# Three-pass matrix product helper on the tensor engine: the pass over the low part of the moving operand issued as two row-tiled halves of the contraction

A Trainium2 kernel in raw Bass, reviewed for correctness before it was run.

## The reference

~~~python
import numpy as np
import jax
import jax.numpy as jnp
def _softmax(x, axis=-1):
    return jax.nn.softmax(x, axis=axis)
def _gelu(x):
    return jax.nn.gelu(x, approximate=True)
def _silu(x):
    return jax.nn.silu(x)
def _sigmoid(x):
    return jax.nn.sigmoid(x)
def _layernorm(x, axis=-1, eps=1e-05):
    m = jnp.mean(x, axis=axis, keepdims=True)
    v = jnp.var(x, axis=axis, keepdims=True)
    return (x - m) / jnp.sqrt(v + eps)
def _scatter_add(tgt, idx, src, axis=0):
    return tgt.at[idx].add(src)
def _segment_sum(src, seg, n):
    return jax.ops.segment_sum(src, seg, n)
kernel_name = 'mk_adj_preln_d1_adj_r2_e95156'
def setup_inputs(seed: int=0):
    np.random.seed(seed)
    _w = jnp.asarray
    def _rec_inputs():
        import jax
        import jax.numpy as jnp
        _gk = jax.random.key(seed)
        x = -0.0005207 + 1.001 * jax.random.normal(jax.random.fold_in(_gk, 1), (4096, 128), jnp.float32)
        _w = (1.0 + jnp.arange(4096, dtype=jnp.float32)) ** (-0.5)
        _w = _w / _w.mean()
        _pij = jnp.clip(0.000488281 * _w[:, None] * _w[None, :], 0.0, 1.0)
        _a = jax.random.uniform(jax.random.fold_in(_gk, 2), (4096, 4096)) < _pij
        _a = jnp.logical_or(_a, jnp.eye(4096, dtype=bool))
        _af = _a.astype(jnp.float32)
        _af = _af * jax.random.uniform(jax.random.fold_in(_gk, 3), (4096, 4096), jnp.float32, 0.05, 1)
        adj = _af
        return (x, adj)
    x, adj = _rec_inputs()
    def _L0_gnn_setup():
        import jax, jax.numpy as jnp
        import numpy as np
        N = 4096
        D = 128
        L = 3
        def _cxin_conv(x, a, eps, W, b):
            ax = a @ x
            h = ax + (1.0 + eps[0]) * ax
            for i in range(L):
                h = jax.nn.relu(h @ W[i].T + b[i])
            return h
        key = jax.random.key(seed)
        ks = jax.random.split(key, 8)
        s = 1.0 / np.sqrt(D)
        return {'x1': jax.random.normal(ks[0], (N, D), jnp.float32), 'x2': jax.random.normal(ks[1], (N, D), jnp.float32), 'G1': jax.random.uniform(ks[2], (N, N), jnp.float32), 'G2': jax.random.uniform(ks[3], (N, N), jnp.float32), 'eps1': jnp.zeros((1,), jnp.float32), 'eps2': jnp.zeros((1,), jnp.float32), 'W1': jax.random.normal(ks[4], (L, D, D), jnp.float32) * s, 'b1': jnp.zeros((L, D), jnp.float32), 'W2': jax.random.normal(ks[5], (L, D, D), jnp.float32) * s, 'b2': jnp.zeros((L, D), jnp.float32), 'Wm': jax.random.normal(ks[6], (D, 2 * D), jnp.float32) * (1.0 / np.sqrt(2 * D)), 'bm': jnp.zeros((D,), jnp.float32)}
    _L0_gnn_all = _L0_gnn_setup()
    _L0_gnn_in = {k: v for k, v in _L0_gnn_all.items() if k in ('x2', 'eps1', 'eps2', 'W1', 'b1', 'W2', 'b2', 'Wm', 'bm')}
    del _L0_gnn_all
    return {'x': x, 'adj': adj, 'L0_gnn_x2': _L0_gnn_in['x2'], 'L0_gnn_eps1': _L0_gnn_in['eps1'], 'L0_gnn_eps2': _L0_gnn_in['eps2'], 'L0_gnn_W1': _L0_gnn_in['W1'], 'L0_gnn_b1': _L0_gnn_in['b1'], 'L0_gnn_W2': _L0_gnn_in['W2'], 'L0_gnn_b2': _L0_gnn_in['b2'], 'L0_gnn_Wm': _L0_gnn_in['Wm'], 'L0_gnn_bm': _L0_gnn_in['bm']}
def reference(x, adj, L0_gnn_x2, L0_gnn_eps1, L0_gnn_eps2, L0_gnn_W1, L0_gnn_b1, L0_gnn_W2, L0_gnn_b2, L0_gnn_Wm, L0_gnn_bm):
    import jax
    import jax.numpy as jnp
    def _L0_gnn_ref(x1, x2, G1, G2, eps1, eps2, W1, b1, W2, b2, Wm, bm):
        import jax, jax.numpy as jnp
        import numpy as np
        N = 4096
        D = 128
        L = 3
        def _cxin_conv(x, a, eps, W, b):
            ax = a @ x
            h = ax + (1.0 + eps[0]) * ax
            for i in range(L):
                h = jax.nn.relu(h @ W[i].T + b[i])
            return h
        out1 = _cxin_conv(x1, G1, eps1, W1, b1)
        out2 = _cxin_conv(x2, G2, eps2, W2, b2)
        merged = jnp.concatenate((out1, out2), axis=1)
        return merged @ Wm.T + bm
    h = jnp.maximum(_layernorm(x, axis=-1), 0.0)
    x = x + _L0_gnn_ref(h, L0_gnn_x2, adj, adj, L0_gnn_eps1, L0_gnn_eps2, L0_gnn_W1, L0_gnn_b1, L0_gnn_W2, L0_gnn_b2, L0_gnn_Wm, L0_gnn_bm)
    return x
_drawn_inputs = setup_inputs
def setup_inputs(seed=0):
    import zlib
    import numpy as np
    out = dict(_drawn_inputs(seed))
    spreads = {'L0_gnn_b1': (0.0, 0.1), 'L0_gnn_b2': (0.0, 0.1), 'L0_gnn_bm': (0.0, 0.1)}
    factors = {}
    for name, (base, spread) in spreads.items():
        noise = np.random.default_rng([zlib.crc32(name.encode()), seed]).standard_normal(out[name].shape)
        drawn = base * np.exp(spread * noise) if base else spread * noise
        out[name] = jnp.asarray(drawn.astype(out[name].dtype))
    for name, factor in factors.items():
        out[name] = (out[name] * factor).astype(out[name].dtype)
    return out
~~~

## The kernel before

This version passed the check below.

~~~python
from contextlib import ExitStack
import concourse.bass as bass
from concourse import mybir
def gnn_layer_kernel(nc, adj_tiles, adj_first, adj_second, x_tiles, x2_tiles, x_t, w_t, bias_t, eps, out_t):
    F32 = mybir.dt.float32
    F32R = mybir.dt.float32r
    ALU = mybir.AluOpType
    ACT = mybir.ActivationFunctionType
    UNITS_ALL, P, UNIT_COLS = adj_tiles.shape
    D = x_t.shape[0]
    N = x_t.shape[1]
    CW = 512
    JB = UNIT_COLS // CW
    CHUNKS = N // CW
    U = UNITS_ALL // CHUNKS
    BLOCKS = N // P
    LINE, OPERAND_AT = 512, 128
    RING = 4
    LAYERS = 3
    STEPS = LAYERS + 1
    MATS = 2 * LAYERS + 2
    LN_EPS = 1e-5
    BRANCH_ORDER = (1, 0)
    FIRST_BRANCH = BRANCH_ORDER[0]
    assert U % RING == 0 and U == 8
    PIECES = ((1, 1, 1, 1), (2, 2))
    X_SLOTS = 4
    WARM_UP = 12
    HALF = JB // 2
    OPENING = [(u, c) for u in range(U - 2) for c in range(2)]
    OPENING += [(u, c) for c in range(2) for u in (U - 2, U - 1)]
    USED_AFTER = [OPENING.index((U - 1, c)) + 1 for c in range(2)]
    TURN = 2
    LAYER_AFTER = {1: 0, 3: 1, 5: 2}
    MERGE_AFTER = 6
    OPERAND_AFTER = {1: 0, 3: 1, 5: 2, 7: 3}
    TURN_LAYER_AFTER = {0: (0, 2), 2: (1, 0), 3: (1, 1), 4: (1, 2)}
    TURN_MERGE_AFTER = {1: 0, 5: 1}
    TURN_OPERAND_AFTER = {3: (0, 2), 4: (0, 3), 5: (1, 0), 6: (1, 1), 7: (1, 2)}
    LAST = CHUNKS - 1
    LAST_LAYER_AFTER = {0: 0, 1: 1, 2: 2}
    LAST_MERGE_AFTER = 3
    LAST_OPERAND_AFTER = {1: 0, 3: 1, 4: 2, 5: 3}
    SPLIT_FROM = 4
    ACT_QUARTERS, DVE_QUARTERS = (0, 2), (1, 3)
    QUARTERS = 4
    QUARTER = CW // QUARTERS
    with ExitStack() as ctx:
        def sb(name, shape, dt=F32):
            return ctx.enter_context(nc.sbuf_tensor(name, shape, dt))
        def place(at, line):
            base = -(-nc.sbuf_base // 32) * 32
            if (at - base) % line:
                sb(f"gap{base}", [P, (at - base) % line // 4])
        def bank(name):
            return ctx.enter_context(nc.psum_tensor(name, [P, CW], F32))
        def sem(name):
            return ctx.enter_context(nc.semaphore(name))
        adj_raw = sb("adj_raw", [P, RING, UNIT_COLS])
        adj_hi = sb("adj_hi", [P, RING, UNIT_COLS], F32R)
        adj_lo = sb("adj_lo", [P, RING, UNIT_COLS], F32R)
        feat_hi = sb("feat_hi", [P, 2, BLOCKS, D], F32R)
        feat_lo = sb("feat_lo", [P, 2, BLOCKS, D], F32R)
        x_rows = sb("x_rows", [P, X_SLOTS, JB, D])
        x2_rows = sb("x2_rows", [P, X_SLOTS, JB, D])
        stats = sb("stats", [P, JB, 6])
        mean_var = sb("mean_var", [P, JB, 2])
        std = sb("std", [P, JB])
        rstd0 = sb("rstd0", [P, JB])
        newton = sb("newton", [P, JB])
        rstd = sb("rstd", [P, JB])
        shift = sb("shift", [P, JB])
        place(OPERAND_AT, LINE)
        w_raw = sb("w_raw", [P, MATS, D])
        w_hi = sb("w_hi", [P, MATS, D], F32R)
        w_lo = sb("w_lo", [P, MATS, D], F32R)
        bias = sb("bias", [P, MATS - 1])
        eps_sb = sb("eps_sb", [P, 2])
        ax_scale = sb("ax_scale", [P, 2])
        root_of_zero = sb("root_of_zero", [P, 1])
        zero = sb("zero", [P, 1])
        ln_eps = sb("ln_eps", [P, 1])
        place(OPERAND_AT, LINE)
        act_f = sb("act_f", [P, 2, CW])
        act_hi = sb("act_hi", [P, 2, CW], F32R)
        act_lo = sb("act_lo", [P, 2, CW], F32R)
        x_res = sb("x_res", [P, CW])
        y_sb = sb("y_sb", [P, CW])
        acc = [bank(f"acc{b}") for b in range(2)]
        hidden = [bank(f"hidden{b}") for b in range(2)]
        merged = bank("merged")
        second_acc = [bank(f"second_acc{b}") for b in range(2)]
        hidden_quarter = [hidden[0], second_acc[0], hidden[1], second_acc[1]]
        merged_pair = [merged, bank("merged_pair")]
        raw_loaded = [sem(f"raw_loaded{s}") for s in range(RING)]
        fine_loaded = [sem(f"fine_loaded{i}") for i in range(sum(len(p) - 1 for p in PIECES))]
        x_loaded = [sem(f"x_loaded{s}") for s in range(X_SLOTS)]
        x2_loaded = [sem(f"x2_loaded{s}") for s in range(X_SLOTS)]
        w_loaded = sem("w_loaded")
        bias_loaded = sem("bias_loaded")
        eps_loaded = sem("eps_loaded")
        res_loaded = sem("res_loaded")
        out_stored = sem("out_stored")
        hi_made = sem("hi_made")
        lo_made = sem("lo_made")
        fine_hi_made = sem("fine_hi_made")
        fine_lo_made = sem("fine_lo_made")
        constants_made = sem("constants_made")
        unit_used = sem("unit_used")
        raw_used = sem("raw_used")
        stats_step = sem("stats_step")
        var_made = sem("var_made")
        std_made = sem("std_made")
        rstd_made = sem("rstd_made")
        feat1_hi_made = sem("feat1_hi_made")
        relu_made = sem("relu_made")
        half_relu_made = sem("half_relu_made")
        half_feat1_made = sem("half_feat1_made")
        feat2_hi_made = sem("feat2_hi_made")
        feat1_lo_made = sem("feat1_lo_made")
        feat2_lo_made = sem("feat2_lo_made")
        w_hi_made = sem("w_hi_made")
        w_lo_made = sem("w_lo_made")
        scale_made = sem("scale_made")
        first_acc_done = sem("first_acc_done")
        hidden_done = [sem(f"hidden_done{b}") for b in range(2)]
        act_hi_made = [sem(f"act_hi_made{b}") for b in range(2)]
        act_f_made = [sem(f"act_f_made{b}") for b in range(2)]
        act_lo_made = [sem(f"act_lo_made{b}") for b in range(2)]
        merged_done = sem("merged_done")
        y_made = sem("y_made")
        quarter_f_made = [sem(f"quarter_f_made{q}") for q in range(QUARTERS)]
        quarter_done = [sem(f"quarter_done{q}") for q in range(QUARTERS)]
        pair_y_made = [sem(f"pair_y_made{p}") for p in range(2)]
        pair_stored = [sem(f"pair_stored{p}") for p in range(2)]
        def f32(ap):
            return ap.bitcast(F32)
        def piece(s, i):
            at = sum(PIECES[s][:i])
            return range(at, at + PIECES[s][i]), (None if i == len(PIECES[s]) - 1
                                                  else sum(len(p) - 1 for p in PIECES[:s]) + i)
        def piece_load(s, i):
            js, n = piece(s, i)
            cols = slice(js.start * CW, js.stop * CW)
            return adj_raw[:, s, cols], (adj_first, adj_second)[s][i], raw_loaded[s] if n is None else fine_loaded[n]
        def quarter(q):
            return slice(q * QUARTER, (q + 1) * QUARTER)
        def pair(p):
            return slice(2 * p * QUARTER, 2 * (p + 1) * QUARTER)
        first, late = BRANCH_ORDER
        block = ctx.enter_context(nc.Block())
        @block.sync
        def _(sp):
            def load_unit(c, u):
                sp.wait_ge(lo_made, c * U + (u + 1 - RING))
                sp.dma_start(adj_raw[:, u % RING, :], adj_tiles[c * U + u]).then_inc(raw_loaded[u % RING], 16)
            def load_x(u):
                if u >= X_SLOTS:
                    sp.wait_ge(feat1_lo_made, u + 1 - X_SLOTS)
                sp.dma_start(x_rows[:, u % X_SLOTS], x_tiles[u]).then_inc(x_loaded[u % X_SLOTS], 16)
            def load_x2(u):
                if u >= X_SLOTS:
                    sp.wait_ge(feat2_lo_made, u + 1 - X_SLOTS)
                sp.dma_start(x2_rows[:, u % X_SLOTS], x2_tiles[u]).then_inc(x2_loaded[u % X_SLOTS], 16)
            load_x(0)
            load_x2(0)
            for s, i in ((0, 2), (1, 0), (1, 1)):
                to, piece_of, done = piece_load(s, i)
                sp.dma_start(to, piece_of).then_inc(done, 16)
            for s, (u, c) in enumerate(OPENING):
                if s < len(PIECES):
                    continue
                if c == 0:
                    load_x2(u)
                    load_x(u)
                if s >= RING:
                    sp.wait_ge(lo_made, s + 1 - RING)
                    if s < RING + len(PIECES):
                        sp.wait_ge(raw_used, s + 1 - RING)
                sp.dma_start(adj_raw[:, s % RING, :], adj_tiles[c * U + u]).then_inc(raw_loaded[s % RING], 16)
                if s == len(OPENING) - 4:
                    sp.dma_start(w_raw[:, :, :], w_t).then_inc(w_loaded, 16)
                    sp.dma_start(bias[:, :], bias_t).then_inc(bias_loaded, 16)
                    sp.dma_start(eps_sb[:, :], eps.partition_broadcast(P)).then_inc(eps_loaded, 16)
            with sp.Fori(TURN, CHUNKS) as c:
                for u in range(U):
                    load_unit(c, u)
            sp.wait_ge(pair_y_made[0], 1)
            sp.dma_start(out_t[:, N - CW:N - 2 * QUARTER], y_sb[:, pair(0)]).then_inc(pair_stored[0], 16)
            sp.wait_ge(pair_stored[0], 16)
            sp.wait_ge(pair_stored[1], 16)
        @block.gpsimd
        def _(pool):
            pool.wait_ge(feat1_lo_made, U)
            pool.dma_start(x_res[:, :], x_t[:, 0:CW]).then_inc(res_loaded, 16)
            with pool.Fori(0, CHUNKS - 1) as c:
                pool.wait_ge(y_made, c + 1)
                pool.dma_start(out_t[:, bass.ds(c * CW, CW)], y_sb[:, :]).then_inc(out_stored, 16)
                pool.wait_ge(out_stored, 16 * (c + 1))
                pool.dma_start(x_res[:, :], x_t[:, bass.ds(c * CW + CW, CW)]).then_inc(res_loaded, 16)
            pool.wait_ge(out_stored, 16 * (CHUNKS - 1))
        @block.scalar
        def _(act):
            def high_of_unit(c, u):
                act.wait_ge(raw_loaded[u % RING], 16 * (c * (U // RING) + (u // RING + 1)))
                act.wait_ge(unit_used, c * U + (u + 1 - RING))
                nc.scalar.activation(adj_hi[:, u % RING, :], adj_raw[:, u % RING, :], ACT.Copy).then_inc(hi_made, 1)
            def source(m, k, b):
                if k > 0:
                    act.wait_ge(hidden_done[b], m * LAYERS + k)
                    return hidden[b], dict(func=ACT.Relu, bias=bias[:, b * LAYERS + k - 1:b * LAYERS + k])
                if b == FIRST_BRANCH:
                    act.wait_ge(first_acc_done, m + 1)
                else:
                    act.wait_ge(unit_used, USED_AFTER[m] if isinstance(m, int) and m < TURN else m * U + U)
                if isinstance(m, int) and m == 1:
                    act.wait_ge(merged_done, 1)
                return (second_acc if isinstance(m, int) and m == 1 else acc)[b], dict(func=ACT.Identity, scale=ax_scale[:, b:b + 1])
            def branch_operand(m, k, b):
                src, how = source(m, k, b)
                nc.scalar.activation(act_hi[:, b, :], src[:, :], **how).then_inc(act_hi_made[b], 1)
                nc.scalar.activation(act_f[:, b, :], src[:, :], **how).then_inc(act_f_made[b], 1)
            def operand(m, k):
                for b in BRANCH_ORDER:
                    branch_operand(m, k, b)
            def piece_high(s, i):
                js, n = piece(s, i)
                cols = slice(js.start * CW, js.stop * CW)
                act.wait_ge(raw_loaded[s] if n is None else fine_loaded[n], 16)
                nc.scalar.activation(adj_hi[:, s, cols], adj_raw[:, s, cols], ACT.Copy).then_inc(
                    hi_made if n is None else fine_hi_made, 1)
            def high_of_opening(s):
                act.wait_ge(raw_loaded[s % RING], 16 * (s // RING + 1))
                if s >= RING:
                    act.wait_ge(unit_used, s + 1 - RING)
                nc.scalar.activation(adj_hi[:, s % RING, :], adj_raw[:, s % RING, :], ACT.Copy).then_inc(hi_made, 1)
            def high_of_x2(u):
                act.wait_ge(x2_loaded[u % X_SLOTS], 16 * (u // X_SLOTS + 1))
                nc.scalar.activation(feat_hi[:, 1, u * JB:(u + 1) * JB, :], x2_rows[:, u % X_SLOTS],
                                     ACT.Copy).then_inc(feat2_hi_made, 1)
            def std_of_x(u):
                act.wait_ge(var_made, u + 1)
                nc.scalar.activation(std[:, :], mean_var[:, :, 1], ACT.Sqrt, bias=ln_eps[:, :]).then_inc(std_made, 1)
            def rectify_half(h, rectified, rounded):
                blocks = slice(h * HALF, (h + 1) * HALF)
                for j in range(blocks.start, blocks.stop):
                    xs = x_rows[:, 0, j, :]
                    last = nc.scalar.activation(xs, xs, ACT.Relu, bias=shift[:, j:j + 1], scale=rstd[:, j:j + 1])
                last.then_inc(rectified, 1)
                act.wait_ge(rectified, 1)
                nc.scalar.activation(feat_hi[:, 0, blocks, :], x_rows[:, 0, blocks, :], ACT.Copy).then_inc(rounded, 1)
            def rectify(u):
                act.wait_ge(rstd_made, u + 1)
                for j in range(JB):
                    xs = x_rows[:, u % X_SLOTS, j, :]
                    last = nc.scalar.activation(xs, xs, ACT.Relu, bias=shift[:, j:j + 1], scale=rstd[:, j:j + 1])
                last.then_inc(relu_made, 1)
                act.wait_ge(relu_made, u + 1)
                nc.scalar.activation(feat_hi[:, 0, u * JB:(u + 1) * JB, :], x_rows[:, u % X_SLOTS],
                                     ACT.Copy).then_inc(feat1_hi_made, 1)
            for i in (0, 1, 3):
                to, piece_of, done = piece_load(0, i)
                act.dma_start(to, piece_of).then_inc(done, 16)
            act.wait_ge(constants_made, 2)
            nc.scalar.activation(root_of_zero[:, :], zero[:, :], ACT.Sqrt)
            piece_high(0, 0)
            std_of_x(0)
            piece_high(0, 1)
            high_of_x2(0)
            act.wait_ge(rstd_made, 1)
            rectify_half(0, half_relu_made, half_feat1_made)
            piece_high(0, 2)
            piece_high(0, 3)
            rectify_half(1, relu_made, feat1_hi_made)
            piece_high(1, 0)
            piece_high(1, 1)
            high_of_x2(1)
            std_of_x(1)
            high_of_opening(2)
            high_of_opening(3)
            rectify(1)
            for u in range(2, U - 2):
                high_of_x2(u)
                std_of_x(u)
                high_of_opening(2 * u)
                high_of_opening(2 * u + 1)
                rectify(u)
            for u in (U - 2, U - 1):
                high_of_x2(u)
                std_of_x(u)
                high_of_opening(OPENING.index((u, 0)))
                rectify(u)
            for u in (U - 2, U - 1):
                high_of_opening(OPENING.index((u, 1)))
            act.wait_ge(w_loaded, 16)
            nc.scalar.activation(w_hi[:, :, :], w_raw[:, :, :], ACT.Copy).then_inc(w_hi_made, 1)
            act.wait_ge(bias_loaded, 16)
            act.wait_ge(scale_made, 1)
            branch_operand(0, 0, first)
            high_of_unit(TURN, 0)
            branch_operand(0, 0, late)
            high_of_unit(TURN, 1)
            operand(0, 1)
            for u in range(2, U):
                high_of_unit(TURN, u)
                if u in TURN_OPERAND_AFTER:
                    operand(*TURN_OPERAND_AFTER[u])
            operand(1, STEPS - 1)
            with act.Fori(TURN + 1, LAST) as c:
                for u in range(U):
                    high_of_unit(c, u)
                    if u in OPERAND_AFTER:
                        operand(c - 1, OPERAND_AFTER[u])
            for u in range(U):
                high_of_unit(LAST, u)
                if u in LAST_OPERAND_AFTER:
                    operand(LAST - 1, LAST_OPERAND_AFTER[u])
            for k in range(STEPS):
                branch_operand(LAST, k, first)
            act.wait_ge(unit_used, CHUNKS * U)
            for q in range(QUARTERS):
                nc.scalar.activation(act_f[:, late, quarter(q)], acc[late][:, quarter(q)], ACT.Identity,
                                     scale=ax_scale[:, late:late + 1]).then_inc(quarter_f_made[q], 1)
            for l in range(LAYERS):
                for q in ACT_QUARTERS:
                    act.wait_ge(quarter_done[q], l + 1)
                    nc.scalar.activation(act_f[:, late, quarter(q)], hidden_quarter[q][:, 0:QUARTER], ACT.Relu,
                                         bias=bias[:, late * LAYERS + l:late * LAYERS + l + 1]).then_inc(
                                             quarter_f_made[q], 1)
            act.wait_ge(pair_y_made[1], 1)
            act.dma_start(out_t[:, N - 2 * QUARTER:N], y_sb[:, pair(1)]).then_inc(pair_stored[1], 16)
            act.wait_ge(pair_stored[1], 16)
        @block.vector
        def _(dve):
            chain = [0]
            def step(ins):
                chain[0] += 1
                ins.then_inc(stats_step, 1)
                dve.wait_ge(stats_step, chain[0])
            def low_of_unit(c, u):
                dve.wait_ge(raw_loaded[u % RING], 16 * (c * (U // RING) + (u // RING + 1)))
                dve.wait_ge(hi_made, c * U + (u + 1))
                dve.wait_ge(unit_used, c * U + (u + 1 - RING))
                nc.vector.tensor_tensor(adj_lo[:, u % RING, :], adj_raw[:, u % RING, :], f32(adj_hi[:, u % RING, :]),
                                        ALU.subtract).then_inc(lo_made, 1)
            def low_of_branch(m, k, b):
                dve.wait_ge(act_hi_made[b], m * STEPS + (k + 1))
                dve.wait_ge(act_f_made[b], m * STEPS + (k + 1))
                nc.vector.tensor_tensor(act_lo[:, b, :], act_f[:, b, :], f32(act_hi[:, b, :]),
                                        ALU.subtract).then_inc(act_lo_made[b], 1)
            def low_of_operand(m, k):
                for b in BRANCH_ORDER:
                    low_of_branch(m, k, b)
            def result(m):
                dve.wait_ge(merged_done, m + 1)
                dve.wait_ge(res_loaded, 16 * (m + 1))
                nc.vector.scalar_tensor_tensor(y_sb[:, :], merged[:, :], bias[:, MATS - 2:MATS - 1], x_res[:, :],
                                               ALU.add, ALU.add).then_inc(y_made, 1)
            def variances(u):
                dve.wait_ge(x_loaded[u % X_SLOTS], 16 * (u // X_SLOTS + 1))
                for j in range(JB):
                    last = nc.vector.bn_stats(stats[:, j, :], x_rows[:, u % X_SLOTS, j, :])
                step(last)
                for j in range(JB):
                    last = nc.vector.bn_aggr(mean_var[:, j, :], stats[:, j, :])
                last.then_inc(var_made, 1)
            def scale_and_shift(u):
                r0, nt = rstd0[:, :], newton[:, :]
                dve.wait_ge(var_made, u + 1)
                dve.wait_ge(std_made, u + 1)
                step(nc.vector.reciprocal(r0, std[:, :]))
                step(nc.vector.scalar_tensor_tensor(nt, r0, -0.5, r0, ALU.mult, ALU.mult))
                step(nc.vector.scalar_tensor_tensor(nt, mean_var[:, :, 1], LN_EPS, nt, ALU.add, ALU.mult))
                step(nc.vector.scalar_tensor_tensor(rstd[:, :], nt, 1.5, r0, ALU.add, ALU.mult))
                nc.vector.scalar_tensor_tensor(shift[:, :], mean_var[:, :, 0], -1.0, rstd[:, :],
                                               ALU.mult, ALU.mult).then_inc(rstd_made, 1)
            def piece_low(s, i):
                js, n = piece(s, i)
                cols = slice(js.start * CW, js.stop * CW)
                if n is None:
                    dve.wait_ge(raw_loaded[s], 16)
                    dve.wait_ge(hi_made, s + 1)
                else:
                    dve.wait_ge(fine_loaded[n], 16)
                    dve.wait_ge(fine_hi_made, n + 1)
                nc.vector.tensor_tensor(adj_lo[:, s, cols], adj_raw[:, s, cols], f32(adj_hi[:, s, cols]),
                                        ALU.subtract).then_inc(lo_made if n is None else fine_lo_made, 1)
            def low_of_opening(s):
                dve.wait_ge(raw_loaded[s % RING], 16 * (s // RING + 1))
                dve.wait_ge(hi_made, s + 1)
                if s >= RING:
                    dve.wait_ge(unit_used, s + 1 - RING)
                nc.vector.tensor_tensor(adj_lo[:, s % RING, :], adj_raw[:, s % RING, :], f32(adj_hi[:, s % RING, :]),
                                        ALU.subtract).then_inc(lo_made, 1)
            def low_of_x2(u):
                rows = slice(u * JB, (u + 1) * JB)
                dve.wait_ge(x2_loaded[u % X_SLOTS], 16 * (u // X_SLOTS + 1))
                dve.wait_ge(feat2_hi_made, u + 1)
                nc.vector.tensor_tensor(feat_lo[:, 1, rows, :], x2_rows[:, u % X_SLOTS], f32(feat_hi[:, 1, rows, :]),
                                        ALU.subtract).then_inc(feat2_lo_made, 1)
            def low_of_x(u):
                rows = slice(u * JB, (u + 1) * JB)
                dve.wait_ge(feat1_hi_made, u + 1)
                dve.wait_ge(relu_made, u + 1)
                nc.vector.tensor_tensor(feat_lo[:, 0, rows, :], x_rows[:, u % X_SLOTS], f32(feat_hi[:, 0, rows, :]),
                                        ALU.subtract).then_inc(feat1_lo_made, 1)
            nc.vector.memset(zero[:, :], 0.0).then_inc(constants_made, 1)
            nc.vector.memset(ln_eps[:, :], LN_EPS).then_inc(constants_made, 1)
            variances(0)
            scale_and_shift(0)
            piece_low(0, 0)
            piece_low(0, 1)
            low_of_x2(0)
            piece_low(0, 2)
            piece_low(0, 3)
            variances(1)
            low_of_x(0)
            piece_low(1, 0)
            piece_low(1, 1)
            low_of_x2(1)
            scale_and_shift(1)
            low_of_opening(2)
            low_of_opening(3)
            low_of_x(1)
            for u in range(2, U - 2):
                variances(u)
                scale_and_shift(u)
                low_of_x2(u)
                low_of_opening(2 * u)
                low_of_opening(2 * u + 1)
                low_of_x(u)
            for u in (U - 2, U - 1):
                variances(u)
                scale_and_shift(u)
                low_of_x2(u)
                low_of_opening(OPENING.index((u, 0)))
                low_of_x(u)
            for u in (U - 2, U - 1):
                low_of_opening(OPENING.index((u, 1)))
            dve.wait_ge(w_hi_made, 1)
            nc.vector.tensor_tensor(w_lo[:, :, :], w_raw[:, :, :], f32(w_hi[:, :, :]),
                                    ALU.subtract).then_inc(w_lo_made, 1)
            dve.wait_ge(eps_loaded, 16)
            dve.wait_ge(bias_loaded, 16)
            nc.vector.tensor_scalar(ax_scale[:, :], eps_sb[:, :], 1.0, 1.0, ALU.add, ALU.add).then_inc(scale_made, 1)
            low_of_branch(0, 0, first)
            low_of_unit(TURN, 0)
            low_of_branch(0, 0, late)
            low_of_unit(TURN, 1)
            low_of_operand(0, 1)
            for u in range(2, U):
                low_of_unit(TURN, u)
                if u in TURN_OPERAND_AFTER:
                    if TURN_OPERAND_AFTER[u] == (1, 0):
                        result(0)
                    low_of_operand(*TURN_OPERAND_AFTER[u])
            low_of_operand(1, STEPS - 1)
            result(1)
            with dve.Fori(TURN + 1, LAST) as c:
                for u in range(U):
                    low_of_unit(c, u)
                    if u in OPERAND_AFTER:
                        low_of_operand(c - 1, OPERAND_AFTER[u])
                result(c - 1)
            for u in range(U):
                low_of_unit(LAST, u)
                if u in LAST_OPERAND_AFTER:
                    low_of_operand(LAST - 1, LAST_OPERAND_AFTER[u])
            result(LAST - 1)
            for k in range(STEPS):
                low_of_branch(LAST, k, first)
            for l in range(LAYERS):
                for q in DVE_QUARTERS:
                    dve.wait_ge(quarter_done[q], l + 1)
                    nc.vector.tensor_scalar(act_f[:, late, quarter(q)], hidden_quarter[q][:, 0:QUARTER],
                                            bias[:, late * LAYERS + l:late * LAYERS + l + 1], 0.0,
                                            ALU.add, ALU.max).then_inc(quarter_f_made[q], 1)
            dve.wait_ge(res_loaded, 16 * CHUNKS)
            for p in range(2):
                for q in (2 * p, 2 * p + 1):
                    dve.wait_ge(quarter_done[q], LAYERS + 1)
                nc.vector.scalar_tensor_tensor(y_sb[:, pair(p)], merged_pair[p][:, 0:2 * QUARTER],
                                               bias[:, MATS - 2:MATS - 1], x_res[:, pair(p)],
                                               ALU.add, ALU.add).then_inc(pair_y_made[p], 1)
        @block.tensor
        def _(pe):
            def product(out, lhs_hi, lhs_lo, rhs_hi, rhs_lo, start, stop, lo_ready):
                nc.tensor.matmul(out, lhs_lo, rhs_hi, start=start, stop=False)
                nc.tensor.matmul(out, lhs_hi, rhs_hi, start=False, stop=False)
                if lo_ready is not None:
                    pe.wait_ge(*lo_ready)
                return nc.tensor.matmul(out, lhs_hi, rhs_lo, start=False, stop=stop)
            def columns(u, j):
                return u % RING, slice(j * CW, (j + 1) * CW)
            def opening_bank(c, b):
                return (second_acc if c else acc)[b]
            def passes(out, s, b, passes_of, blocks=range(JB), start=False):
                u = OPENING[s][0]
                for k, (feat, adj) in enumerate(passes_of):
                    for j in blocks:
                        slot, cols = columns(s, j)
                        last = nc.tensor.matmul(out[:, :], feat[:, b, u * JB + j, :], adj[:, slot, cols],
                                                start=start and k == 0 and j == blocks[0], stop=False)
                return last
            def raw_aggregate(s, pieces):
                u, c = OPENING[s]
                out = opening_bank(c, first)
                pe.wait_ge(x2_loaded[u], 16)
                for i in pieces:
                    js, n = piece(s, i)
                    pe.wait_ge(raw_loaded[s] if n is None else fine_loaded[n], 16)
                    for j in js:
                        slot, cols = columns(s, j)
                        last = nc.tensor.matmul(out[:, :], x2_rows[:, u, j, :], adj_raw[:, slot, cols],
                                                start=(j == 0), stop=False)
                last.then_inc(raw_used, 1)
            def opening_of_first():
                out = opening_bank(0, late)
                pe.wait_ge(half_feat1_made, 1)
                pe.wait_ge(fine_hi_made, HALF)
                passes(out, 0, late, [(feat_hi, adj_hi)], range(HALF), start=True)
                pe.wait_ge(fine_lo_made, HALF)
                passes(out, 0, late, [(feat_hi, adj_lo)], range(HALF))
                pe.wait_ge(feat1_hi_made, 1)
                pe.wait_ge(hi_made, 1)
                passes(out, 0, late, [(feat_hi, adj_hi)], range(HALF, JB))
                pe.wait_ge(lo_made, 1)
                passes(out, 0, late, [(feat_hi, adj_lo)], range(HALF, JB))
                pe.wait_ge(feat1_lo_made, 1)
                signal(0, late, passes(out, 0, late, [(feat_lo, adj_hi)]))
            def opening_of_second():
                halves = range(HALF), range(HALF, JB)
                out = opening_bank(1, late)
                pe.wait_ge(fine_hi_made, len(PIECES[0]))
                passes(out, 1, late, [(feat_hi, adj_hi)], halves[0], start=True)
                pe.wait_ge(fine_lo_made, len(PIECES[0]))
                passes(out, 1, late, [(feat_hi, adj_lo)], halves[0])
                pe.wait_ge(hi_made, 2)
                passes(out, 1, late, [(feat_hi, adj_hi)], halves[1])
                passes(out, 1, late, [(feat_lo, adj_hi)])
                pe.wait_ge(lo_made, 2)
                passes(out, 1, late, [(feat_hi, adj_lo)], halves[1])
                pe.wait_ge(feat2_hi_made, 1)
                pe.wait_ge(feat2_lo_made, 1)
                signal(0, late, passes(opening_bank(1, first), 1, first,
                                       [(feat_hi, adj_hi), (feat_lo, adj_hi), (feat_hi, adj_lo)], halves[1]))
            def passes_aggregate(s, b):
                u, c = OPENING[s]
                out = opening_bank(c, b)
                pe.wait_ge(hi_made, s + 1)
                if b == first:
                    pe.wait_ge(feat2_hi_made, u + 1)
                    passes(out, s, b, [(feat_hi, adj_hi)])
                    pe.wait_ge(feat2_lo_made, u + 1)
                    passes(out, s, b, [(feat_lo, adj_hi)])
                    pe.wait_ge(lo_made, s + 1)
                    passes(out, s, b, [(feat_hi, adj_lo)])
                else:
                    pe.wait_ge(feat1_hi_made, u + 1)
                    pe.wait_ge(lo_made, s + 1)
                    passes(out, s, b, [(feat_hi, adj_hi), (feat_hi, adj_lo)])
                    pe.wait_ge(feat1_lo_made, u + 1)
                    signal(u, b, passes(out, s, b, [(feat_lo, adj_hi)]))
            def opening_aggregate(s, b):
                u, c = OPENING[s]
                out = opening_bank(c, b)
                pe.wait_ge(hi_made, s + 1)
                pe.wait_ge(feat2_hi_made if b else feat1_hi_made, u + 1)
                pe.wait_ge(feat2_lo_made if b else feat1_lo_made, u + 1)
                for j in range(JB):
                    slot, cols = columns(s, j)
                    last = product(out[:, :], feat_hi[:, b, u * JB + j, :], feat_lo[:, b, u * JB + j, :],
                                   adj_hi[:, slot, cols], adj_lo[:, slot, cols],
                                   start=False, stop=(u == U - 1 and j == JB - 1),
                                   lo_ready=(lo_made, s + 1) if j == 0 else None)
                signal(u, b, last)
            def aggregate(c, u, b):
                if u == 0:
                    pe.wait_ge(act_f_made[b], 1 if isinstance(c, int) and c == TURN else (c - 1) * STEPS + 1)
                pe.wait_ge(hi_made, c * U + (u + 1))
                for j in range(JB):
                    s, cols = columns(u, j)
                    last = product(acc[b][:, :], feat_hi[:, b, u * JB + j, :], feat_lo[:, b, u * JB + j, :],
                                   adj_hi[:, s, cols], adj_lo[:, s, cols],
                                   start=(u == 0 and j == 0), stop=(u == U - 1 and j == JB - 1),
                                   lo_ready=(lo_made, c * U + (u + 1)) if j == 0 else None)
                signal(u, b, last)
            def signal(u, b, last):
                if b != FIRST_BRANCH:
                    last.then_inc(unit_used, 1)
                elif u == U - 1:
                    last.then_inc(first_acc_done, 1)
            def branch_layer(m, l, b):
                w = b * LAYERS + l
                pe.wait_ge(act_hi_made[b], m * STEPS + (l + 1))
                pe.wait_ge(act_f_made[b], m * STEPS + (l + 1))
                product(hidden[b][:, :], w_hi[:, w, :], w_lo[:, w, :], act_hi[:, b, :], act_lo[:, b, :],
                        start=True, stop=True,
                        lo_ready=(act_lo_made[b], m * STEPS + (l + 1))).then_inc(hidden_done[b], 1)
            def layer(m, l):
                if isinstance(m, int) and m == 0 and l == 0:
                    pe.wait_ge(w_hi_made, 1)
                    pe.wait_ge(w_lo_made, 1)
                for b in BRANCH_ORDER:
                    branch_layer(m, l, b)
            def merge(m):
                for b in BRANCH_ORDER:
                    w = 2 * LAYERS + b
                    pe.wait_ge(act_hi_made[b], m * STEPS + STEPS)
                    last = product(merged[:, :], w_hi[:, w, :], w_lo[:, w, :], act_hi[:, b, :], act_lo[:, b, :],
                                   start=(b == BRANCH_ORDER[0]), stop=(b == BRANCH_ORDER[1]), lo_ready=(act_lo_made[b], m * STEPS + STEPS))
                last.then_inc(merged_done, 1)
            def last_merge_of_first():
                w, ready = 2 * LAYERS + first, LAST * STEPS + STEPS
                pe.wait_ge(act_hi_made[first], ready)
                for p in range(2):
                    product(merged_pair[p][:, 0:2 * QUARTER], w_hi[:, w, :], w_lo[:, w, :], act_hi[:, first, pair(p)],
                            act_lo[:, first, pair(p)], start=True, stop=False,
                            lo_ready=(act_lo_made[first], ready) if p == 0 else None)
            def quarter_layer(l, q):
                pe.wait_ge(quarter_f_made[q], l + 1)
                nc.tensor.matmul(hidden_quarter[q][:, 0:QUARTER], w_raw[:, late * LAYERS + l, :],
                                 act_f[:, late, quarter(q)], start=True, stop=True).then_inc(quarter_done[q], 1)
            def quarter_merge(q):
                pe.wait_ge(quarter_f_made[q], LAYERS + 1)
                at = (q % 2) * QUARTER
                nc.tensor.matmul(merged_pair[q // 2][:, at:at + QUARTER], w_raw[:, 2 * LAYERS + late, :],
                                 act_f[:, late, quarter(q)], start=False, stop=(q % 2 == 1)).then_inc(quarter_done[q], 1)
            ones = nc.const_aps.tensor(1.0, [P, CW], mybir.dt.bfloat16)
            for _ in range(WARM_UP):
                nc.tensor.matmul(merged[:, :], ones[:, 0:P], ones[:, :], start=True, stop=True)
            raw_aggregate(0, range(len(PIECES[0])))
            raw_aggregate(1, [0])
            opening_of_first()
            opening_of_second()
            for b in BRANCH_ORDER:
                for at in (2, 3):
                    passes_aggregate(at, b)
            for s in range(4, len(OPENING), 2):
                for b in BRANCH_ORDER:
                    for at in (s, s + 1):
                        opening_aggregate(at, b)
                    if s == len(OPENING) - 2:
                        layer(0, 0 if b == first else 1)
            for u in range(U):
                for b in BRANCH_ORDER:
                    aggregate(TURN, u, b)
                if u in TURN_LAYER_AFTER:
                    layer(*TURN_LAYER_AFTER[u])
                if u in TURN_MERGE_AFTER:
                    merge(TURN_MERGE_AFTER[u])
            with pe.Fori(TURN + 1, LAST) as c:
                for u in range(U):
                    for b in BRANCH_ORDER:
                        aggregate(c, u, b)
                    if u in LAYER_AFTER:
                        layer(c - 1, LAYER_AFTER[u])
                    if u == MERGE_AFTER:
                        merge(c - 1)
            for u in range(SPLIT_FROM):
                for b in BRANCH_ORDER:
                    aggregate(LAST, u, b)
                if u in LAST_LAYER_AFTER:
                    layer(LAST - 1, LAST_LAYER_AFTER[u])
                if u == LAST_MERGE_AFTER:
                    merge(LAST - 1)
            for u in range(SPLIT_FROM, U):
                aggregate(LAST, u, first)
            for u in range(SPLIT_FROM, U):
                aggregate(LAST, u, late)
                if u < U - 1:
                    branch_layer(LAST, u - SPLIT_FROM, first)
            last_merge_of_first()
            for l in range(LAYERS):
                for q in range(QUARTERS):
                    quarter_layer(l, q)
            for q in range(QUARTERS):
                quarter_merge(q)
def kernel(x, adj, L0_gnn_x2, L0_gnn_eps1, L0_gnn_eps2, L0_gnn_W1, L0_gnn_b1, L0_gnn_W2, L0_gnn_b2, L0_gnn_Wm,
           L0_gnn_bm):
    import numpy as np
    import concourse.bacc as bacc
    from concourse import mybir
    from concourse.bass_utils import run_bass_kernel_spmd
    P, CW, JB = 128, 512, 4
    x, adj, x2 = np.asarray(x), np.asarray(adj), np.asarray(L0_gnn_x2)
    n, d = x.shape
    units = n // (P * JB)
    def rows(a):
        return np.ascontiguousarray(a.reshape(units, JB, P, d).transpose(0, 2, 1, 3))
    adj_tiles = adj.reshape(n // CW, CW, units, JB, P).transpose(0, 2, 4, 3, 1)
    adj_units = adj_tiles.reshape(n // CW * units, P, JB, CW)
    ins = {
        "adj_first": adj_units[0].transpose(1, 0, 2),
        "adj_second": adj_units[units].reshape(P, 2, JB // 2 * CW).transpose(1, 0, 2),
        "adj_tiles": adj_tiles.reshape(n // CW * units, P, JB * CW),
        "x_tiles": rows(x),
        "x2_tiles": rows(x2),
        "x_t": x.T,
        "w_t": np.concatenate([np.asarray(L0_gnn_W1).transpose(2, 0, 1), np.asarray(L0_gnn_W2).transpose(2, 0, 1),
                               np.asarray(L0_gnn_Wm).reshape(d, 2, d).transpose(2, 1, 0)], axis=1),
        "bias_t": np.concatenate([np.asarray(L0_gnn_b1), np.asarray(L0_gnn_b2),
                                  np.asarray(L0_gnn_bm).reshape(1, d)]).T,
        "eps": np.concatenate([np.asarray(L0_gnn_eps1), np.asarray(L0_gnn_eps2)]),
    }
    ins = {k: np.ascontiguousarray(v) for k, v in ins.items()}
    nc = bacc.Bacc("TRN2", target_bir_lowering=False, num_devices=1)
    aps = {k: nc.dram_tensor(k, v.shape, mybir.dt.from_np(v.dtype), kind="ExternalInput").ap() for k, v in ins.items()}
    out_t = nc.dram_tensor("out_t", (d, n), mybir.dt.float32, kind="ExternalOutput").ap()
    gnn_layer_kernel(nc, out_t=out_t, **aps)
    r = run_bass_kernel_spmd(nc, [ins], core_ids=[0])
    return r.results[0]["out_t"].T
~~~

## The change

The helper `product` forms a float32-accurate product from float32r high and low parts in three accumulating passes. The change divides the last pass, high stationary against low moving, into two contractions of 64 partitions, each addressed to its own half of the array rows with `tile_position`. Both halves add into the accumulator that the first two passes opened. The second half carries the stop flag and is returned, so callers attach their semaphores to it as before.

~~~diff
--- before.py
+++ after.py
@@ -488,9 +488,10 @@
                 nc.tensor.matmul(out, lhs_lo, rhs_hi, start=start, stop=False)
                 nc.tensor.matmul(out, lhs_hi, rhs_hi, start=False, stop=False)
                 if lo_ready is not None:
                     pe.wait_ge(*lo_ready)
-                return nc.tensor.matmul(out, lhs_hi, rhs_lo, start=False, stop=stop)
+                nc.tensor.matmul(out, lhs_hi[0:64], rhs_lo[0:64], start=False, stop=False, tile_position=(0, 0))
+                return nc.tensor.matmul(out, lhs_hi[64:128], rhs_lo[64:128], start=False, stop=stop, tile_position=(64, 0))
             def columns(u, j):
                 return u % RING, slice(j * CW, (j + 1) * CW)
             def opening_bank(c, b):
                 return (second_acc if c else acc)[b]
~~~

## The check

The check is the build for the chip, then a run in the instruction-level simulator with its race detector on. The run must end, and the outputs must be finite and agree with the reference within bounds. The ways it can end:

A. it passes
B. a data race: two accesses to the same memory (SBUF, PSUM or DRAM) that nothing orders, a PSUM bank conflict among them
C. a semaphore race: a wait that different increments can meet, or an increment or clear that is not ordered with a wait and can change what the wait sees
D. deadlock or hang: instructions wait on each other for ever, whether the build finds the cycle, the simulator stops, or the run times out
E. NaN or inf turns up in an output or on the way
F. wrong values: finite, but they differ from the reference by more than the check allows
G. a read of memory that was never written or still holds another tile's data, or an access out of bounds
H. the build refuses the kernel: no space, an operand or instruction that the hardware rules do not allow, or a check of the builder such as low-precision accumulation
I. the chip stops the program with an error

## The review, before the run

**Where the change acts.** `product` serves `opening_aggregate`, `aggregate`, `branch_layer`, `merge` and `last_merge_of_first`. The opening's first four units use `passes` and `raw_aggregate`, so the new code first runs in `opening_aggregate(4, first)`. There `OPENING[4]` is (2, 0), the output is `acc[1]`, the stationary block is `feat_hi[:, 1, 8, :]` and the moving operand is `adj_lo[:, 0, 0:512]`.

**PSUM, the main risk.** The two new instructions are `matmul(out, lhs_hi[0:64], rhs_lo[0:64], ..., tile_position=(0, 0))` and the same on `[64:128]` at `(64, 0)`.
- Each has 128 stationary columns, so each writes all 128 partitions of `out`. That is four quadrants and 512 fp32 columns, or 256 in `last_merge_of_first`.
- The two use disjoint row groups of the array and the same PSUM bank. Nothing stands between them: `pe.wait_ge(*lo_ready)` comes before both, and the first carries no `then_inc`.
- The Trainium skill, "TensorE: Matmul & The Clock Gate", says that matmuls on different row tiles overlap, starting about 4 ns apart. Its packing recipe gives each row tile its own bank.
- The Trainium skill, "PSUM — Partial Sum Buffer", says that different row tiles may not access one bank at the same time and that software must keep them apart. Measured, such pairs raise a collision error from four fp32 columns per matmul.
- In-order start and completion does not separate them, because the 512-column streams overlap almost entirely.

The old full-array pass used all rows, so successive accumulations into one bank followed each other through the same array. The new pair loses that property, and it recurs for every `j` in each of these calls.

**Other PSUM use.** Zero flags are sound. The first pass alone has `start=start`, both halves use `start=False`, and the written bits are set on all columns by then. Outside the quarter steps of the last chunk, readers of `acc`, `hidden` and `merged` wait for a semaphore on the returned `(64, 0)` matmul. It is issued last and is as long as its partner, so completion order covers the `(0, 0)` half.

**Semaphore counts.** One instruction is returned per `product`, as before. `unit_used`, `first_acc_done`, `hidden_done` and `merged_done` keep their increments per trip. The `lo_ready` wait still precedes every read of a low moving operand for the first `j`. No wait value depends on the number of matmuls. No hang and no semaphore race follows.

**SBUF reuse.** `adj_lo` and `adj_hi` slots are freed by `unit_used`, on the last matmul of the late branch wherever `product` is used. Both halves precede or are that instruction. `act_lo` is protected through `hidden_done` and `merged_done` as before.

**Shapes and indices.** `lhs_hi` and `rhs_lo` are sliced on dim 0, the partitions. 64 + 64 covers K = 128 exactly once. The tile rows 0 and 64 match the operands' start partitions, and the output starts at partition 0, matching column tile 0. The float32r dtype is the same on both sides. The skill ties float32r to a full column group, which M = 128 satisfies, so a refusal by the build is possible but not indicated.

**Numerics and unwritten data.** Two half sums added in fp32 differ from one sum only by rounding. All 128 partitions of the low operands are written by full-height `tensor_tensor` instructions before the wait passes. NaN or wrong values would need the collision itself to be modelled as corrupted data.

**Least trusted place.** The two adjacent row-tiled matmuls into the same `out`, with no ordering between them. The remaining doubt is whether the race detector treats row tiles of one engine as concurrent or takes the engine as strictly serial, in which case the arithmetic is right and the run passes.

A 24%, B 60%, C 1%, D 1%, E 1%, F 3%, G 1%, H 7%, I 2%

Forecast: B

## The result

The version failed with a data race.

~~~text
PsumBankConflict: PSUM bank conflict (core 0): PE WRITE(acc1) and the earlier PE WRITE(acc1) both use PSUM bank 1, partitions 0-31, and nothing orders them: the earlier instruction is PE instruction #99 and engine PE is only synchronized with PE instructions through #30. PSUM collision: two Tensor Engine matmuls from different row tiles (stationary operands at SBUF partitions 0 and 64, tiling mode 64x128) write the same PSUM bank quadrant (partitions 0-127 and 0-127) without ordering. The PE array runs different row tiles of one tiling mode concurrently; on trn2 this is NRT error 1004 (PSUM_COLLISION) at 4 or more fp32 columns per matmul and silently wrong sums at 1-2 columns. Order the two with a semaphore wait, or put them on different banks. (neuron-cc's scheduler fences such pairs, in a pass concourse does not run; Tile serializes the accesses to each PSUM bank.)
Prior Instruction I-1348 :  PE Matmult wait:S[lo_made]>=5 out=[dt.float32@acc1_set:[[512, 128], [1, 512]]] in=[dt.float32r@adj_lo_set:[[8192, 64], [1, 512]], dt.float32r@feat_hi_set+5120:[[8192, 64], [1, 128]]] start_tensor_calc=False stop_tensor_calc=False tile_size=(64, 128) tile_position=(0, 0) 
Current Instruction I-1349 :  PE Matmult out=[dt.float32@acc1_set:[[512, 128], [1, 512]]] in=[dt.float32r@adj_lo_set+524288:[[8192, 64], [1, 512]], dt.float32r@feat_hi_set+529408:[[8192, 64], [1, 128]]] start_tensor_calc=False stop_tensor_calc=False tile_size=(64, 128) tile_position=(64, 0) 
~~~

## Why

**The fault.** In `product`, the third pass became two matmuls into one `out`: `nc.tensor.matmul(out, lhs_hi[0:64], rhs_lo[0:64], start=False, stop=False, tile_position=(0, 0))`, then the same on `[64:128]` at `tile_position=(64, 0)`. Splitting the contraction leaves the output unsplit. Each half has 128 stationary columns, so each writes all 128 partitions of the same bank. The halves sit on different row tiles of one tiling mode (64x128), which the array runs concurrently, and no wait stands between them.

**Placing the reported pair.** The operands in the message fit the first call of `opening_aggregate`.
- The wait `S[lo_made]>=5` is `lo_made, s + 1` with s = 4. `OPENING[4]` is (2, 0).
- `feat_hi` holds 2 × 32 × 128 = 8192 elements per partition. Offset 5120 is 4096 for branch 1 plus 8 × 128, so the block is `u * JB + j` = 8, with u = 2 and j = 0.
- `adj_lo` is at offset 0: slot 0, first 512 columns. The second half adds 64 × 8192 = 524288 to both operands, which is partition 64.
- The branch is `first`, and the output is `acc[1]`, the `acc1` of the message.

**Where #99 and #30 come from.** Counting matmuls from 1 in code order reproduces both numbers. The warm-up gives 12, the two `raw_aggregate` calls give 4 and 2, and `opening_of_first` gives 12, which ends at 30. `opening_of_second` gives 18 and four `passes_aggregate` calls give 48, which ends at 96. In the first `product`, the low-by-high and high-by-high passes are 97 and 98, and the `(0, 0)` half is 99.

The 30th matmul is the one that raises `unit_used` to 1. Before producing the fifth `lo_made`, the vector engine waits in `low_of_opening(4)` for `unit_used` ≥ 1. When PE passes `lo_made` ≥ 5 it has therefore learnt, through that chain, that its own matmuls through #30 are complete. Nothing tells it that #99 is complete. The numbers fit exactly, though the tool does not print this chain.

**Repair.** No repair is shown as such, but the version before the change is one, and it passed the check. It restores the single line `return nc.tensor.matmul(out, lhs_hi, rhs_lo, start=False, stop=stop)`. That cures the fault rather than hiding it, because the full-array matmul leaves no second row tile to write the bank at the same time.

The message names two other ways. Both are not run.
- An increment on the first half with a wait before the second; the second half and the first half of the next `j` are such a pair again and need the same. `product` is also called inside `pe.Fori`, so the wait value would have to follow the loop counter, and the overlap of the two halves would be given up.
- A second bank for one half. The two sums must then be added afterwards, the second bank needs its own first matmul with `start=True`, and the code already allocates all eight banks.

The `lo_ready` wait, the start and stop flags and the callers' semaphores have nothing to do with the fault.

**Not settled.** The message shows only the first pair. By the code the same pair arises in every call of `product`, with 512 columns, or 256 in `last_merge_of_first`. Whether the detector would also object to a half beside a neighbouring full-array matmul is not shown, nor is whether the values would have been right had the check continued.

## On a chip

Yes. The tool message gives NRT error 1004 (PSUM_COLLISION) at 4 or more fp32 columns per matmul, and every pair here has 512 or 256 columns. The Trainium skill, "PSUM — Partial Sum Buffer", reports the same as measured for two row tiles of one tiling mode; what the sums would be at these widths is not shown.

## The review in hindsight

The forecast was right, in letter and in place. The deciding step was to ask what each half writes rather than what it reads: the operands are disjoint, but both outputs cover all 128 partitions of one bank. The review then closed the tempting way out with "In-order start and completion does not separate them".

It also located the first conflicting call, with `acc[1]`, block 8 and slot 0, and the printed operands confirm this. Its remaining doubt, whether the detector takes one engine as strictly serial, is answered by the message: it does not for row tiles. No real flaw shows.

## What to carry to other kernels

When a contraction is split over row tiles of the array, check the output as well as the inputs: splitting K leaves every half covering the whole output, so halves that share one `out` write the same partitions and columns of one bank. Matmuls on different row tiles of one tiling mode run concurrently, so program order on the tensor engine does not keep their PSUM writes apart. Check that each row tile has its own bank, opened by its own start flag, or that a wait on a semaphore incremented by the first matmul or a later one, or an explicit drain, stands between the writes; otherwise keep the full-array matmul.
